# A change to a kernel

A Trainium2 kernel in Tile. Each change is traced through the code before it is run; then its result is given, and at the end why.

## The inputs

From the reference program:

~~~python
kernel_name = 'mk_adaln_attn_ffn_d1_seqx_r8_0d0b8c'
~~~

The reference program's inputs, by name, type and shape:

~~~text
x: float32 [64, 32, 512]
itok_B_0_15: int32 [64]
condB_codebook: float32 [64]
L0_cond_weights: float32 [16, 32, 32]
L0_attn_Wq: float32 [512, 4096]
L0_attn_bq: float32 [4096]
L0_attn_Wk: float32 [512, 4096]
L0_attn_bk: float32 [4096]
L0_attn_Wv: float32 [512, 4096]
L0_attn_bv: float32 [4096]
L0_attn_Wo: float32 [4096, 512]
L0_attn_bo: float32 [512]
L0_attn_gq: float32 [4096]
L0_attn_gk: float32 [4096]
L0_cond2_weight: float32 [512, 512]
L0_cond2_scale_log: float32 [512, 4, 1]
L0_cond2_lora_A: float32 [64, 512]
L0_cond2_lora_B: float32 [512, 64]
L0_ffn_A: float32 [8, 16, 512]
L0_ffn_B: float32 [8, 512, 16]
L0_ffn_Wr: float32 [8, 512]
L0_ffn_br: float32 [8]
~~~

## The kernel

This version passes the check below. Lines that stand in the diff are not repeated here, as marked.

~~~python
# ... lines 1 to 4 stand in the diff
from concourse.masks import make_identity
from concourse._compat import with_exitstack
F32 = mybir.dt.float32
FR = mybir.dt.float32r
I32 = mybir.dt.int32
AF = mybir.ActivationFunctionType
ALU = mybir.AluOpType
AX = mybir.AxisListType
P = 128
NB, C, T = 64, 32, 512
NTOK = NB * C
HD = 128
NH = 32
INNER = NH * HD
# ... lines 19 to 28 stand in the diff
    cp = ctx.enter_context(tc.tile_pool(name="const", bufs=1))
    big = ctx.enter_context(tc.tile_pool(name="big", bufs=1))
# ... lines 31 to 83 stand in the diff
        nc.vector.reciprocal(mx, mx)
        nc.vector.tensor_scalar(cb, cb, mx, None, ALU.mult)
        th = cp.tile([P, 63], F32, name="th")
        nc.vector.tensor_tensor(th, cb[:, 0:63], cb[:, 1:64], ALU.add)
        nc.vector.tensor_scalar(th, th, 0.5, None, ALU.mult)
        lo = cp.tile([P, 2, 64], F32, name="leaf_lo")
        hi = cp.tile([P, 2, 64], F32, name="leaf_hi")
        nc.vector.memset(lo[:, 0, 0:1], -BIG)
        nc.vector.memset(hi[:, 0, 0:1], BIG)
        n, cur = 1, 0
        while n < 64:
            span = 64 // n
            t = th[:, span // 2 - 1 :: span]
            l0, h0 = lo[:, cur, 0:n], hi[:, cur, 0:n]
            l1 = lo[:, 1 - cur, 0 : 2 * n].rearrange("p (n two) -> p two n", two=2)
            h1 = hi[:, 1 - cur, 0 : 2 * n].rearrange("p (n two) -> p two n", two=2)
            nc.vector.tensor_copy(l1[:, 0, :], l0)
            nc.vector.tensor_tensor(l1[:, 1, :], l0, t, ALU.max)
            nc.vector.tensor_tensor(h1[:, 0, :], h0, t, ALU.min)
# ... lines 103 to 389 stand in the diff
    ar = np.concatenate([a["L0_ffn_A"].reshape(128, T), a["L0_ffn_Wr"]], axis=0)
    arrays = {
        "x": a["x"],
# ... lines 393 to 404 stand in the diff
        "bt": a["L0_ffn_B"].transpose(0, 2, 1).reshape(128, T),
        "br": a["L0_ffn_br"],
    }
    nc = bacc.Bacc("TRN2", target_bir_lowering=False, num_devices=1)
    feed, args = {}, []
    for name, v in arrays.items():
        v = np.ascontiguousarray(v)
        feed[f"in_{name}"] = v
        args.append(nc.dram_tensor(f"in_{name}", v.shape, mybir.dt.from_np(v.dtype), kind="ExternalInput").ap())
    args.append(nc.dram_tensor("out_0", _OUT[0], mybir.dt.from_np(np.dtype(_OUT[1])), kind="ExternalOutput").ap())
    with tile.TileContext(nc) as tc:
        adaln_attn_ffn(tc, *args)
    r = run_bass_kernel_spmd(nc, [feed], core_ids=[0])
    return r.results[0]["out_0"]
~~~

## The check

Each version is built for the chip and then run in the instruction-level simulator with its race detector on. The run must end, and the outputs must be finite and agree with the reference within bounds. A version can fail by a data race, a semaphore race, a deadlock, NaN or inf, wrong values, a read of memory that it has not written, or a refusal by the build. The simulator fills memory that was never written with NaN and refuses most reads of bytes that still belong to an earlier tile. Tile gives a tile its slot at its first write; tiles of one tag take their slots in the order in which the code first writes them, while other ready work may be reordered; a deadlock over slots is found when the kernel is built.

## Change 1, to the kernel above

~~~diff
--- before.py
+++ after.py
@@ -1,4 +1,4 @@
-from contextlib import ExitStack
+import math
 import concourse.bass as bass
 import concourse.tile as tile
 from concourse import mybir
@@ -19,10 +19,13 @@
 NHALF = 2
 TH = NTOK // NHALF
 GH = TH // P
+NG = NTOK // P
 NBLK = TH // 512
 KC = T // P
 EPS = 1e-6
 BIG = 3.0e38
+W2K = 20
+WHL = 8
 @with_exitstack
 def adaln_attn_ffn(ctx, tc, x, itok, cbk, wcond, wqk, wvo, vecs, bo, w2, slog, lat, lbt, ar, bt, br, out):
     nc = tc.nc
@@ -31,53 +34,243 @@
     wp = ctx.enter_context(tc.tile_pool(name="wp", bufs=1))
     sp = ctx.enter_context(tc.tile_pool(name="small", bufs=1))
     pp = ctx.enter_context(tc.tile_pool(name="pp", bufs=1, space=bass.MemoryType.PSUM))
+    dp = ctx.enter_context(tc.tile_pool(name="dram", bufs=1, space=bass.MemoryType.DRAM))
     def psum(name):
-        return pp.tile([P, 512], F32, tag="mm", bufs=5, name=name)
+        return pp.tile([P, 512], F32, tag="mm", bufs=6, name=name)
     def psum2(name):
-        return pp.tile([P, 512], F32, tag="sp", bufs=3, name=name)
+        return pp.tile([P, 512], F32, tag="sp", bufs=2, name=name)
     def w2k(name, dt=F32):
-        return sp.tile([P, 512], dt, tag="w2k", bufs=11, name=name)
+        return sp.tile([P, 512], dt, tag="w2k", bufs=W2K, name=name)
+    def arena(i, dt, name):
+        return big.tile([P, 2, 512], dt, tag=f"u{i}", name=name)
+    def bcast(v, n, name, pool=cp):
+        t = pool.tile([P, n], v.dtype, name=name)
+        nc.scalar.dma_start(t, v.rearrange("(o n) -> o n", o=1).to_broadcast([P, n]))
+        return t
+    xf = x.rearrange("b c t -> (b c) t")
+    of = out.rearrange("b c t -> (b c) t")
     idx_f = cp.tile([P, NB], I32, name="idx_f")
     nc.sync.dma_start(idx_f, itok.rearrange("(o n) -> o n", o=1).to_broadcast([P, NB]))
     lane = cp.tile([P, 1], I32, name="lane")
     for j in range(4):
         nc.gpsimd.iota(lane[32 * j : 32 * j + 32, :], pattern=[[0, 1]], base=0, channel_multiplier=1)
-    idx = cp.tile([P, NTOK // P], I32, name="idx")
+    idx = cp.tile([P, NG], I32, name="idx")
     for j in range(4):
         q = slice(32 * j, 32 * j + 32)
         nc.vector.tensor_scalar(idx[q, :], idx_f.rearrange("p (g j) -> p j g", j=4)[q, j, :], float(C), None, ALU.mult)
-        nc.vector.tensor_tensor(idx[q, :], idx[q, :], lane[q, :].to_broadcast([32, NTOK // P]), ALU.add)
-    wc = cp.tile([P, NTOK // P, C], F32, name="wc")
-    for g in range(NTOK // P):
+        nc.vector.tensor_tensor(idx[q, :], idx[q, :], lane[q, :].to_broadcast([32, NG]), ALU.add)
+    wc = cp.tile([P, NG, C], F32, name="wc")
+    def gather(g):
         nc.gpsimd.indirect_dma_start(
             wc[:, g, :], None, wcond.rearrange("s c d -> (s c) d"),
             bass.IndirectOffsetOnAxis(ap=idx[:, g : g + 1], axis=0),
         )
-    vec = cp.tile([P, 5, NH], F32, name="vec")
-    nc.scalar.dma_start(vec, vecs)
-    bq, bk, bv = vec[:, 0, :], vec[:, 1, :], vec[:, 2, :]
-    gg = cp.tile([P, NH], F32, name="gg")
-    nc.vector.tensor_tensor(gg, vec[:, 3, :], vec[:, 4, :], ALU.mult)
-    ident = cp.tile([P, P], F32, name="ident")
-    make_identity(nc, ident)
-    ones = cp.tile([P, C], F32, name="ones")
-    nc.vector.memset(ones, 1.0)
-    bob = cp.tile([P, T], F32, name="bob")
-    nc.scalar.dma_start(bob, bo.rearrange("(o n) -> o n", o=1).to_broadcast([P, T]))
-    brb = cp.tile([P, 8], F32, name="brb")
-    nc.scalar.dma_start(brb, br.rearrange("(o n) -> o n", o=1).to_broadcast([P, 8]))
-    art = cp.tile([P, KC, 136], F32, name="art")
-    nc.scalar.dma_start(art, ar)
-    btt = cp.tile([P, T], F32, name="btt")
-    nc.scalar.dma_start(btt, bt)
-    bd = [cp.tile([P, 2, 4, P], F32, name=f"bd{i}") for i in range(2)]
-    for t in bd:
-        nc.gpsimd.memset(t, 0.0)
-    weff = big.tile([P, KC, T], F32, tag="weff", name="weff")
+    def split(dst_h, dst_l, src):
+        nc.scalar.copy(dst_h, src)
+        nc.vector.tensor_tensor(dst_l, src, dst_h.bitcast(F32), ALU.subtract)
+    def pair(tag, name):
+        return [big.tile([P, 2, 512], FR, tag=tag + e, name=name + e) for e in "hl"]
+    def hidden(hf, blk, A, f32s):
+        bdw = w2k(f"bdw{hf}_{blk}").rearrange("p (g t) -> p g t", g=4)
+        nc.vector.memset(bdw, 0.0)
+        xs = []
+        for g in range(4):
+            tg = hf * GH + 4 * blk + g
+            xt = w2k(f"x{tg}")
+            nc.sync.dma_start(xt, xf[tg * P : (tg + 1) * P, :])
+            xs.append(xt)
+        if hf == 0:
+            for g in range(4):
+                gather(4 * blk + g)
+        for g in range(4):
+            for j in range(4):
+                q = slice(32 * j, 32 * j + 32)
+                nc.vector.tensor_copy(bdw[q, g, q], wc[q, hf * GH + 4 * blk + g, :])
+        for k in range(2):
+            A[blk, k] = pair(f"a{blk}{k}", f"a{hf}_{blk}{k}")
+        for c in range(KC):
+            ps = psum(f"hid{hf}_{blk}_{c}")
+            for g in range(4):
+                nc.tensor.matmul(
+                    ps[:, g * P : (g + 1) * P], xs[g][:, c * P : (c + 1) * P], bdw[:, g, :], start=True, stop=True
+                )
+            f = w2k(f"hf{hf}_{blk}_{c}")
+            nc.scalar.copy(f, ps)
+            h, l = A[blk, c // 2]
+            split(h[:, c % 2, :], l[:, c % 2, :], f)
+            f32s[blk, c] = f
+    def combine(hf, A, f):
+        dst = {}
+        for i, s in enumerate(("s2", "s1", "s3", "s4")):
+            dst[s] = A[s] = [arena(2 * i + e, FR, f"{s}{hf}_{e}") for e in range(2)]
+        for k in range(2):
+            def t(name, a, b, op):
+                r = w2k(f"{name}{hf}_{k}")
+                nc.vector.tensor_tensor(r, a, b, op)
+                return r
+            s1 = t("s1", f[1, k], f[1, k + 2], ALU.add)
+            s2 = t("s2", s1, f[0, k], ALU.subtract)
+            split(dst["s2"][0][:, k, :], dst["s2"][1][:, k, :], s2)
+            split(dst["s1"][0][:, k, :], dst["s1"][1][:, k, :], s1)
+            s3 = t("s3", f[0, k], f[1, k], ALU.subtract)
+            split(dst["s3"][0][:, k, :], dst["s3"][1][:, k, :], s3)
+            s4 = t("s4", f[0, k + 2], s2, ALU.subtract)
+            split(dst["s4"][0][:, k, :], dst["s4"][1][:, k, :], s4)
+    def w_hi(name):
+        return wp.tile([P, 512], FR, tag="whi", bufs=WHL, name="h" + name)
+    def w_lo(name):
+        return wp.tile([P, 512], FR, tag="wlo", bufs=WHL, name="l" + name)
+    def w_raw(src, name):
+        raw = wp.tile([P, 7, 256], F32, tag="raw", bufs=2, name="r" + name)
+        nc.sync.dma_start(raw[:, 0:4, :], src.rearrange("p (s n) -> p s n", s=4))
+        return raw
+    def w_split(raw, sel, name):
+        n = len(range(7)[sel])
+        h, l = w_hi(name)[:, : n * 256], w_lo(name)[:, : n * 256]
+        split(h.rearrange("p (s n) -> p s n", s=n), l.rearrange("p (s n) -> p s n", s=n), raw[:, sel, :])
+        return h, l
+    def qk_weights(hf, p, i):
+        name = f"w{hf}_{p}_{i}"
+        r = w_raw(wqk[p, i], name)
+        b11, b12, b22, b21 = (r[:, s, :] for s in range(4))
+        nc.vector.tensor_tensor(r[:, 4, :], b22, b12, ALU.subtract)
+        nc.vector.tensor_tensor(b12, b12, b11, ALU.subtract)
+        nc.vector.tensor_tensor(r[:, 5, :], b22, b12, ALU.subtract)
+        nc.vector.tensor_tensor(r[:, 6, :], b21, r[:, 5, :], ALU.subtract)
+        res = {}
+        for k, (sel, prods) in enumerate((
+            (slice(0, 4, 3), (1, 2)), (slice(1, 6, 4), (5, 6)), (slice(2, 5, 2), (3, 7)), (slice(6, 7), (4,)),
+        )):
+            h, l = w_split(r, sel, f"{name}_{k}")
+            for e, prod in enumerate(prods):
+                res[prod] = (h[:, e * 256 : e * 256 + 256], l[:, e * 256 : e * 256 + 256])
+        return res
+    def mm3(ps, a, b, first, last):
+        (ah, al), (bh, bl) = a, b
+        nc.tensor.matmul(ps, al, bh, start=first, stop=False)
+        nc.tensor.matmul(ps, ah, bl, start=False, stop=False)
+        nc.tensor.matmul(ps, ah, bh, start=False, stop=last)
+    def phase_a(hf, A, first):
+        S = big.tile([P, NH // 2, 512], F32, tag="S", name=f"S{hf}")
+        sums = big.tile([P, 2, TH], F32, tag="sums", name=f"sums{hf}")
+        left = {1: A[0, 0], 2: A[0, 1], 3: A["s4"], 4: A[1, 1], 5: A["s1"], 6: A["s2"], 7: A["s3"]}
+        units = [(p, i) for p in range(NH // 2) for i in range(2)]
+        cur = first
+        prev, outs = {}, {}
+        for n, (p, i) in enumerate(units):
+            name = f"{hf}_{p}_{i}"
+            bias = (bq, bk)[i]
+            w = cur
+            def prod(k):
+                ps = psum(f"p{k}{name}")
+                for t in range(2):
+                    s = slice(t * P, t * P + P)
+                    mm3(ps, (w[k][0][:, s], w[k][1][:, s]), (left[k][0][:, t, :], left[k][1][:, t, :]), t == 0, t == 1)
+                return ps
+            def finish(e, blk, t, p=p, i=i, name=name):
+                h = 2 * p + e
+                acc = sums[:, i, blk * 512 : blk * 512 + 512]
+                if p == 0 and e == blk:
+                    nc.scalar.activation(acc, t, AF.Square)
+                else:
+                    sq = w2k(f"sq{name}_{e}_{blk}")
+                    nc.scalar.activation(sq, t, AF.Square)
+                    nc.gpsimd.tensor_tensor(acc, acc, sq, ALU.add)
+                if i == 1:
+                    nc.scalar.activation(t, t, AF.Copy, scale=gg[:, h : h + 1])
+                outs[i, e, blk] = t
+            def plus(u, ps, tag):
+                t = w2k(f"{tag}{name}")
+                nc.vector.tensor_tensor(t, u, ps, ALU.add)
+                return t
+            def result(u, ps, e, blk):
+                h = 2 * p + e
+                t = w2k(f"c{name}_{e}_{blk}")
+                nc.vector.scalar_tensor_tensor(t, ps, bias[:, h : h + 1], u, ALU.add, ALU.add)
+                finish(e, blk, t)
+            p1 = prod(1)
+            u1 = w2k(f"u1{name}")
+            nc.scalar.copy(u1, p1)
+            result(u1, prod(2), 0, 0)
+            u2 = plus(u1, prod(6), "u2")
+            if i == 0 and p > 0:
+                scores(hf, p - 1, prev, S)
+            p5 = prod(5)
+            u4 = plus(u2, p5, "u4")
+            if n + 1 < len(units):
+                cur = qk_weights(hf, *units[n + 1])
+            u3 = plus(u2, prod(7), "u3")
+            result(u3, p5, 1, 1)
+            result(u4, prod(3), 1, 0)
+            result(u3, prod(4), 0, 1)
+            if i == 1:
+                prev, outs = outs, {}
+        scores(hf, NH // 2 - 1, prev, S)
+        return S, sums
+    def scores(hf, p, outs, S):
+        ps = psum2(f"s{hf}_{p}")
+        for e in range(2):
+            for blk in range(NBLK):
+                q, k = outs[0, e, blk], outs[1, e, blk]
+                for b in range(16):
+                    j, col = b % 4, e * 256 + (4 * blk + b // 4) * 32
+                    nc.tensor.matmul(
+                        ps[32 * j : 32 * j + 32, col : col + 32], q[:, b * 32 : b * 32 + 32], k[:, b * 32 : b * 32 + 32],
+                        start=True, stop=True,
+                    )
+        nc.scalar.copy(S[:, p, :], ps)
+    def rms(hf, sums):
+        vps = psum2(f"var{hf}")
+        for g in range(GH):
+            nc.tensor.matmul(vps[:, 256 + 2 * g : 258 + 2 * g], sums[:, 0, g * P : (g + 1) * P], ones[:, 0:2], start=True, stop=True)
+        for b in range(TH // C):
+            j = b % 4
+            nc.tensor.matmul(
+                vps[32 * j : 32 * j + 32, (b // 4) * 32 : (b // 4) * 32 + 32], ones, sums[:, 1, b * 32 : b * 32 + 32],
+                start=True, stop=True,
+            )
+        n = 256 + 2 * GH
+        var, rs, t, F = (w2k(f"{s}{hf}")[:, :n] for s in ("var", "rs", "rst", "Fw"))
+        F = sp.tile([P, 256], F32, tag="F", bufs=1, name=f"F{hf}")
+        nc.vector.tensor_scalar(var, vps[:, :n], 1.0 / INNER, EPS, ALU.mult, ALU.add)
+        nc.scalar.activation(rs, var, AF.Sqrt)
+        nc.vector.reciprocal(rs, rs)
+        nc.vector.tensor_tensor(t, rs, rs, ALU.mult)
+        nc.vector.tensor_tensor(t, t, var, ALU.mult)
+        nc.vector.tensor_scalar(t, t, -0.5, 1.5, ALU.mult, ALU.add)
+        nc.vector.tensor_tensor(rs, rs, t, ALU.mult)
+        rq = rs[:, 256:n].rearrange("p (g two) -> p g two", two=2)[:, :, 0:1].to_broadcast([P, GH, 32])
+        nc.vector.tensor_tensor(
+            F.rearrange("p (g k) -> p g k", g=GH), rs[:, 0:256].rearrange("p (g k) -> p g k", g=GH), rq, ALU.mult
+        )
+        nc.vector.tensor_scalar(F, F, 1.0 / (HD ** 0.5), None, ALU.mult)
+        return F
     meff = cp.tile([P, KC, 136], F32, name="meff")
-    def quant_setup():
-        cb = cp.tile([P, 64], F32, name="cb")
-        nc.scalar.dma_start(cb, cbk.rearrange("(o n) -> o n", o=1).to_broadcast([P, 64]))
+    def exp_full(v):
+        n = v.shape[1]
+        e = lambda name, dt=F32: cp.tile([P, n], dt, name=name)
+        k, r, p, kh, a = (e(f"exp_{c}") for c in "krpha")
+        rnd = 12582912.0
+        nc.vector.tensor_scalar(v, v, -110.0, 100.0, ALU.max, ALU.min)
+        nc.vector.tensor_scalar(k, v, math.log2(math.e), rnd, ALU.mult, ALU.add)
+        nc.vector.tensor_scalar(k, k, rnd, None, ALU.subtract)
+        nc.vector.scalar_tensor_tensor(r, k, -0.693359375, v, ALU.mult, ALU.add)
+        nc.vector.scalar_tensor_tensor(r, k, 2.12194440e-4, r, ALU.mult, ALU.add)
+        nc.vector.tensor_scalar(p, r, 1.0 / 40320, None, ALU.mult)
+        for d in (5040, 720, 120, 24, 6, 2, 1):
+            nc.vector.scalar_tensor_tensor(p, p, 1.0 / d, r, ALU.add, ALU.mult)
+        nc.vector.tensor_scalar(p, p, 1.0, None, ALU.add)
+        nc.vector.tensor_scalar(kh, k, 0.5, rnd, ALU.mult, ALU.add)
+        nc.vector.tensor_scalar(kh, kh, rnd, None, ALU.subtract)
+        nc.vector.tensor_tensor(k, k, kh, ALU.subtract)
+        for i, t in enumerate((k, kh)):
+            nc.vector.tensor_scalar(a, t, 127.0, 8388608.0, ALU.add, ALU.mult)
+            bits = e(f"exp_bits{i}", I32)
+            nc.vector.tensor_copy(bits, a)
+            nc.vector.tensor_tensor(p, p, bits.bitcast(F32), ALU.mult)
+        return p
+    def quant_tables():
+        cb = bcast(cbk, 64, "cb")
         mx = cp.tile([P, 1], F32, name="cbmax")
         nc.vector.tensor_reduce(mx, cb, AX.X, ALU.max, apply_absolute_value=True)
         nc.vector.tensor_scalar(mx, mx, 1e-8, None, ALU.max)
@@ -103,287 +296,260 @@
             nc.vector.tensor_copy(h1[:, 1, :], h0)
             n, cur = 2 * n, 1 - cur
         lo, hi = lo[:, cur, :], hi[:, cur, :]
-        reach = cp.tile([P, 64], F32, name="reach")
+        reach, keep, val, last, step = (cp.tile([P, 64], F32, name=s) for s in ("reach", "keep", "val", "last", "step"))
         nc.vector.tensor_tensor(reach, lo, hi, ALU.is_lt)
-        keep = cp.tile([P, 64], F32, name="keep")
         nc.vector.tensor_scalar(keep, reach, -1.0, 1.0, ALU.mult, ALU.add)
-        val = cp.tile([P, 64], F32, name="val")
         nc.vector.tensor_tensor(val, reach, cb, ALU.mult)
-        last = cp.tile([P, 64], F32, name="last")
         nc.vector.tensor_tensor_scan(last, keep, val, 0.0, ALU.mult, ALU.add)
-        step = cp.tile([P, 64], F32, name="step")
         nc.vector.tensor_copy(step[:, 0:1], val[:, 0:1])
         nc.vector.tensor_tensor(step[:, 1:64], cb[:, 1:64], last[:, 0:63], ALU.subtract)
         nc.vector.tensor_tensor(step[:, 1:64], step[:, 1:64], reach[:, 1:64], ALU.mult)
-        sc = cp.tile([P, KC, 4], F32, name="sc")
-        nc.scalar.dma_start(sc, slog)
-        nc.scalar.activation(sc, sc, AF.Exp)
-        rsc = cp.tile([P, KC, 4], F32, name="rsc")
+        sl = cp.tile([P, 4 * KC], F32, name="sl")
+        nc.scalar.dma_start(sl, slog)
+        sc = exp_full(sl)
+        rsc = cp.tile([P, 4 * KC], F32, name="rsc")
         nc.vector.reciprocal(rsc, sc)
-        la = cp.tile([64, T], F32, name="la")
-        nc.scalar.dma_start(la, lat)
-        lb = cp.tile([64, T], F32, name="lb")
-        nc.scalar.dma_start(lb, lbt)
-        nc.scalar.dma_start(weff, w2.rearrange("(c p) i -> p c i", p=P))
-        return lo, step, sc, rsc, la, lb
-    def quant_steps():
-        lo, step, sc, rsc, la, lb = quant_setup()
+        return lo, step, sc.rearrange("p (c g) -> p c g", c=KC), rsc.rearrange("p (c g) -> p c g", c=KC)
+    def quant_steps(c):
+        lo, step, sc, rsc = tables
+        nd = arena(6, F32, f"nd{c}")
+        nrm, delta = nd[:, 0, :], nd[:, 1, :]
+        ac = arena(7, F32, f"ac{c}")
+        acc, art = ac[:, 0, :], ac[:, 1, 0:136]
+        la, lb = w2k(f"la{c}"), w2k(f"lb{c}")
+        nc.scalar.dma_start(la[0:64, :], lat)
+        nc.scalar.dma_start(lb[0:64, 0:P], lbt[:, c * P : (c + 1) * P])
+        nc.scalar.dma_start(nrm, w2[c * P : (c + 1) * P, :])
+        nc.scalar.dma_start(art, ar[:, c, :])
+        ps = psum(f"lora{c}")
+        nc.tensor.matmul(ps, lb[0:64, 0:P], la[0:64, :], start=True, stop=True)
+        nc.scalar.activation(delta, ps, AF.Copy, scale=0.5)
+        nc.vector.tensor_tensor(nrm, nrm, delta, ALU.add)
+        n3 = nrm.rearrange("p (g i) -> p g i", g=4)
+        nc.vector.tensor_tensor(n3, n3, rsc[:, c, :].unsqueeze(2).to_broadcast([P, 4, P]), ALU.mult)
         yield
+        for j in range(64):
+            if j == 0:
+                nc.vector.tensor_scalar(acc, nrm, lo[:, 0:1], step[:, 0:1], ALU.is_gt, ALU.mult)
+            else:
+                m = w2k(f"qm{c}_{j}")
+                nc.vector.tensor_scalar(m, nrm, lo[:, j : j + 1], step[:, j : j + 1], ALU.is_gt, ALU.mult)
+                nc.gpsimd.tensor_tensor(acc, acc, m, ALU.add)
+            yield
+        nc.vector.tensor_tensor(acc, acc, nrm, ALU.subtract)
+        nc.vector.tensor_tensor(acc, acc, nrm, ALU.add)
+        a3 = acc.rearrange("p (g i) -> p g i", g=4)
+        nc.vector.tensor_tensor(a3, a3, sc[:, c, :].unsqueeze(2).to_broadcast([P, 4, P]), ALU.mult)
+        nc.vector.tensor_tensor(acc, acc, delta, ALU.add)
+        yield
+        for i in range(KC):
+            ps = psum(f"meff{c}_{i}")
+            nc.tensor.matmul(ps[:, :136], acc[:, i * P : (i + 1) * P], art, start=True, stop=True)
+            if c == 0:
+                nc.scalar.copy(meff[:, i, :], ps[:, :136])
+            else:
+                nc.vector.tensor_tensor(meff[:, i, :], meff[:, i, :], ps[:, :136], ALU.add)
+            yield
+    def tail(tg, x1):
+        ps = psum(f"xt{tg}")
         for c in range(KC):
-            ps = psum(f"lora{c}")
-            nc.tensor.matmul(ps, lb[:, c * P : (c + 1) * P], la, start=True, stop=True)
-            delta = sp.tile([P, T], F32, tag="delta", bufs=1, name=f"delta{c}")
-            nc.scalar.activation(delta, ps, AF.Copy, scale=0.5)
-            nrm = sp.tile([P, T], F32, tag="nrm", bufs=1, name=f"nrm{c}")
-            nc.vector.tensor_tensor(nrm, weff[:, c, :], delta, ALU.add)
-            n3 = nrm.rearrange("p (g i) -> p g i", g=4)
-            nc.vector.tensor_tensor(n3, n3, rsc[:, c, :].unsqueeze(2).to_broadcast([P, 4, P]), ALU.mult)
-            acc = weff[:, c, :]
-            yield
-            for j in range(64):
-                if j == 0:
-                    nc.vector.tensor_scalar(acc, nrm, lo[:, 0:1], step[:, 0:1], ALU.is_gt, ALU.mult)
-                else:
-                    m = sp.tile([P, T], F32, tag="qm", bufs=2, name=f"qm{c}_{j}")
-                    nc.vector.tensor_scalar(m, nrm, lo[:, j : j + 1], step[:, j : j + 1], ALU.is_gt, ALU.mult)
-                    nc.gpsimd.tensor_tensor(acc, acc, m, ALU.add)
-                yield
-            nc.vector.tensor_tensor(acc, acc, nrm, ALU.subtract)
-            nc.vector.tensor_tensor(acc, acc, nrm, ALU.add)
-            a3 = acc.rearrange("p (g i) -> p g i", g=4)
-            nc.vector.tensor_tensor(a3, a3, sc[:, c, :].unsqueeze(2).to_broadcast([P, 4, P]), ALU.mult)
-            nc.vector.tensor_tensor(acc, acc, delta, ALU.add)
-            yield
-        for i in range(KC):
-            ps = psum(f"meff{i}")
-            for c in range(KC):
-                nc.tensor.matmul(
-                    ps[:, :136], weff[:, c, i * P : (i + 1) * P], art[:, c, :], start=(c == 0), stop=(c == KC - 1)
-                )
-            nc.scalar.copy(meff[:, i, :], ps[:, :136])
+            nc.tensor.transpose(ps[:, c * P : (c + 1) * P], x1[:, c * P : (c + 1) * P], ident)
+        x1t = w2k(f"x1t{tg}")
+        nc.scalar.copy(x1t, ps)
         yield
-    quant = quant_steps()
-    def quant_go(n):
-        for _ in range(n):
-            if next(quant, 0) == 0:
-                return
-    def split(src_dram, name):
-        raw = wp.tile([P, 512], F32, tag="raw", bufs=4, name=f"raw{name}")
-        nc.sync.dma_start(raw, src_dram)
-        hi = wp.tile([P, 512], FR, tag="whi", bufs=6, name=f"whi{name}")
-        lo = wp.tile([P, 512], FR, tag="wlo", bufs=6, name=f"wlo{name}")
-        nc.scalar.copy(hi, raw)
-        nc.vector.tensor_tensor(lo, raw, hi.bitcast(F32), ALU.subtract)
-        return hi, lo
-    def mm3(ps, a, b, k, nk):
-        (ah, al), (bh, bl) = a, b
-        nc.tensor.matmul(ps, al, bh, start=(k == 0), stop=False)
-        nc.tensor.matmul(ps, ah, bl, start=False, stop=False)
-        nc.tensor.matmul(ps, ah, bh, start=False, stop=(k == nk - 1))
-    xf = x.rearrange("b c t -> (b c) t")
-    of = out.rearrange("b c t -> (b c) t")
-    def do_half(hf):
-        base = hf * GH
-        hh = [big.tile([P, KC, 512], FR, tag=f"hh{b}", name=f"hh{hf}_{b}") for b in range(NBLK)]
-        hl = [big.tile([P, KC, 512], FR, tag=f"hl{b}", name=f"hl{hf}_{b}") for b in range(NBLK)]
-        for blk in range(NBLK):
-            bdw = w2k(f"bdw{hf}_{blk}").rearrange("p (g t) -> p g t", g=4)
-            nc.gpsimd.memset(bdw, 0.0)
+        low = psum(f"low{tg}")
+        for c in range(KC):
+            nc.tensor.matmul(low[:, :136], x1t[:, c * P : (c + 1) * P], meff[:, c, :], start=(c == 0), stop=(c == KC - 1))
+        lg = sp.tile([P, 8], F32, tag="lg", bufs=2, name=f"lg{tg}")
+        mx = sp.tile([P, 1], F32, tag="lmx", bufs=2, name=f"lmx{tg}")
+        sm = sp.tile([P, 1], F32, tag="lsm", bufs=2, name=f"lsm{tg}")
+        nc.vector.tensor_tensor(lg, low[:, 128:136], brb, ALU.add)
+        nc.vector.tensor_reduce(mx, lg, AX.X, ALU.max)
+        nc.vector.tensor_scalar(lg, lg, mx, None, ALU.subtract)
+        nc.scalar.activation(lg, lg, AF.Exp)
+        nc.vector.tensor_reduce(sm, lg, AX.X, ALU.add)
+        nc.vector.tensor_scalar(sm, sm, 1.0 / 16.0, None, ALU.mult)
+        nc.vector.reciprocal(sm, sm)
+        ls = sp.tile([P, P], F32, tag="ls", bufs=2, name=f"ls{tg}")
+        nc.vector.scalar_tensor_tensor(
+            ls.rearrange("p (h r) -> p h r", h=8), low[:, 0:128].rearrange("p (h r) -> p h r", h=8), sm,
+            lg.unsqueeze(2).to_broadcast([P, 8, 16]), ALU.mult, ALU.mult,
+        )
+        yield
+        ps = psum(f"lst{tg}")
+        nc.tensor.transpose(ps[:, :P], ls, ident)
+        lst = sp.tile([P, P], F32, tag="lst", bufs=2, name=f"lst{tg}")
+        nc.scalar.copy(lst, ps[:, :P])
+        yield
+        ps = psum(f"out{tg}")
+        nc.tensor.matmul(ps, lst, btt, start=True, stop=True)
+        o = w2k(f"o{tg}")
+        nc.vector.tensor_tensor(o, ps, x1, ALU.add)
+        nc.sync.dma_start(of[tg * P : (tg + 1) * P, :], o)
+        yield
+    def softmax(hf, g2, S, F):
+        name = f"{hf}_{g2}"
+        t = w2k(f"t{name}")
+        t3 = t.rearrange("p (h k) -> p h k", h=2)
+        nc.vector.tensor_tensor(t3, S[:, g2, :].rearrange("p (h k) -> p h k", h=2), F.unsqueeze(1).to_broadcast([P, 2, 256]), ALU.mult)
+        r = t.rearrange("p (n k) -> p n k", k=32)
+        mx = sp.tile([P, 16], F32, tag="mx", bufs=2, name=f"mx{name}")
+        nc.vector.tensor_reduce(mx, r, AX.X, ALU.max)
+        nc.gpsimd.tensor_tensor(r, r, mx.unsqueeze(2).to_broadcast([P, 16, 32]), ALU.subtract)
+        nc.scalar.activation(t, t, AF.Exp)
+        sm = sp.tile([P, 16], F32, tag="sm", bufs=2, name=f"sm{name}")
+        nc.vector.tensor_reduce(sm, r, AX.X, ALU.add)
+        nc.vector.reciprocal(sm, sm)
+        nc.gpsimd.tensor_tensor(r, r, sm.unsqueeze(2).to_broadcast([P, 16, 32]), ALU.mult)
+        return t.rearrange("p (h g k) -> p h g k", h=2, g=GH)
+    def phase_b(hf, A, S, F, side, near_end):
+        bd = [arena(i, F32, f"bd{hf}_{i}").rearrange("p i (g q) -> p i g q", g=4) for i in range(2)]
+        for t in bd:
+            nc.gpsimd.memset(t, 0.0)
+        bob = w2k(f"bo{hf}")
+        nc.scalar.dma_start(bob, bo.rearrange("(o n) -> o n", o=1).to_broadcast([P, T]))
+        xa = []
+        for i in range(GH // 2):
+            t = arena(2 + i, F32, f"xa{hf}_{i}")
+            r0 = (hf * GH + 2 * i) * P
+            nc.sync.dma_start(t, xf[r0 : r0 + 2 * P, :].rearrange("(g p) t -> p g t", p=P))
+            for g in range(2):
+                nc.gpsimd.tensor_tensor(t[:, g, :], t[:, g, :], bob, ALU.add)
+                xa.append(t[:, g, :])
+        def load_group(g2):
+            name = f"{hf}_{g2}"
+            r = w_raw(wvo[g2, 0], "v" + name)
+            vw = [w_split(r, slice(2 * i, 2 * i + 2), f"v{name}_{i}") for i in range(2)]
+            pr = softmax(hf, g2, S, F)
+            r = w_raw(wvo[g2, 1], "o" + name)
+            ow = [w_split(r, slice(2 * i, 2 * i + 2), f"o{name}_{i}") for i in range(2)]
+            return vw, ow, pr
+        def values(n, grp):
+            blk = n % NBLK
+            vw, ow, pr = grp
+            vs = []
+            for gp in range(2):
+                ps = psum(f"v{hf}_{n}_{gp}")
+                for g in range(2):
+                    tk = slice((2 * gp + g) * P, (2 * gp + g + 1) * P)
+                    for c in range(KC):
+                        ah, al = A[blk, c // 2]
+                        vh, vl = vw[c // 2]
+                        w = slice((c % 2) * 256, (c % 2) * 256 + 256)
+                        mm3(
+                            ps[:, g * 256 : (g + 1) * 256], (ah[:, c % 2, tk], al[:, c % 2, tk]), (vh[:, w], vl[:, w]),
+                            c == 0, c == KC - 1,
+                        )
+                v = w2k(f"v{hf}_{n}_{gp}")
+                nc.scalar.copy(v, ps)
+                vs.append(v)
+            bdt = bd[n % 2]
             for j in range(4):
                 q = slice(32 * j, 32 * j + 32)
-                nc.vector.tensor_copy(bdw[q, :, q], wc[q, base + 4 * blk : base + 4 * blk + 4, :])
-            xs = []
-            for g in range(4):
-                tg = base + 4 * blk + g
-                xt = w2k(f"x{tg}")
-                nc.sync.dma_start(xt, xf[tg * P : (tg + 1) * P, :])
-                xs.append(xt)
-            for c in range(KC):
-                ps = psum(f"hid{hf}_{blk}_{c}")
+                nc.vector.transpose(bdt[q, :, :, q], pr[q, :, 4 * blk : 4 * blk + 4, :])
+            return vs, bdt
+        def attend(n, vs, bdt):
+            ath = [w2k(f"ath{hf}_{n}_{i}", FR) for i in range(2)]
+            atl = [w2k(f"atl{hf}_{n}_{i}", FR) for i in range(2)]
+            for i in range(2):
+                ps = psum2(f"pv{hf}_{n}_{i}")
                 for g in range(4):
                     nc.tensor.matmul(
-                        ps[:, g * P : (g + 1) * P], xs[g][:, c * P : (c + 1) * P], bdw[:, g, :],
-                        start=True, stop=True,
+                        ps[:, g * P : (g + 1) * P], vs[g // 2][:, (g % 2) * 256 + i * P : (g % 2) * 256 + (i + 1) * P],
+                        bdt[:, i, g, :], start=True, stop=True,
                     )
-                nc.scalar.copy(hh[blk][:, c, :], ps)
-                nc.vector.tensor_tensor(hl[blk][:, c, :], ps, hh[blk][:, c, :].bitcast(F32), ALU.subtract)
-        S = big.tile([P, NH, 256], F32, tag="S", name=f"S{hf}")
-        sums = big.tile([P, 2, TH], F32, tag="sums", name=f"sums{hf}")
-        for h in range(NH):
-            ws = [split(wqk[h, :, i * 512 : i * 512 + 512], f"qk{hf}_{h}_{i}") for i in range(2)]
-            s_ps = psum2(f"s{hf}_{h}")
-            for blk in range(NBLK):
-                s = slice(blk * 512, blk * 512 + 512)
-                qk = []
+                h = 2 * (n // NBLK) + i
+                b = bv[:, h : h + 1]
+                nc.scalar.activation(ath[i], ps, AF.Identity, bias=b)
+                nc.vector.scalar_tensor_tensor(atl[i], ps, b, ath[i].bitcast(F32), ALU.add, ALU.subtract)
+            return ath, atl
+        def project(n, grp, ath, atl):
+            blk = n % NBLK
+            vw, ow, pr = grp
+            for g in range(4):
+                ps = psum(f"o{hf}_{n}_{g}")
+                tk = slice(g * P, (g + 1) * P)
                 for i in range(2):
-                    ps = psum(f"p{hf}_{h}_{blk}_{i}")
-                    for c in range(KC):
-                        w = slice(c * P, (c + 1) * P)
-                        mm3(ps, (ws[i][0][:, w], ws[i][1][:, w]), (hh[blk][:, c, :], hl[blk][:, c, :]), c, KC)
-                    t = w2k(f"qk{hf}_{h}_{blk}_{i}")
-                    b = (bq, bk)[i][:, h : h + 1]
-                    sq = w2k(f"sq{hf}_{h}_{blk}_{i}")
-                    if h == 0:
-                        sq = sums[:, i, s]
-                    if i == 0:
-                        nc.scalar.activation(t, ps, AF.Identity, bias=b)
-                    else:
-                        nc.vector.tensor_scalar(t, ps, b, gg[:, h : h + 1], ALU.add, ALU.mult)
-                    nc.scalar.activation(sq, ps, AF.Square, bias=b)
-                    if h > 0:
-                        nc.gpsimd.tensor_tensor(sums[:, i, s], sums[:, i, s], sq, ALU.add)
-                    qk.append(t)
-                for b in range(16):
-                    j, col = b % 4, (4 * blk + b // 4) * 32
-                    nc.tensor.matmul(
-                        s_ps[32 * j : 32 * j + 32, col : col + 32],
-                        qk[0][:, b * 32 : b * 32 + 32], qk[1][:, b * 32 : b * 32 + 32],
-                        start=True, stop=True,
-                    )
-            nc.vector.tensor_copy(S[:, h, :], s_ps[:, :256])
-            if hf == 0:
-                quant_go(5)
-        vps = psum(f"var{hf}")
-        for g in range(GH):
-            nc.tensor.matmul(vps[:, 256 + 2 * g : 258 + 2 * g], sums[:, 0, g * P : (g + 1) * P], ones[:, 0:2], start=True, stop=True)
-        for b in range(TH // C):
-            j = b % 4
-            nc.tensor.matmul(
-                vps[32 * j : 32 * j + 32, (b // 4) * 32 : (b // 4) * 32 + 32], ones, sums[:, 1, b * 32 : b * 32 + 32],
-                start=True, stop=True,
-            )
-        n = 256 + 2 * GH
-        var = sp.tile([P, n], F32, tag="var", bufs=1, name=f"varv{hf}")
-        nc.vector.tensor_scalar(var, vps[:, :n], 1.0 / INNER, EPS, ALU.mult, ALU.add)
-        rs = sp.tile([P, n], F32, tag="rs", bufs=1, name=f"rs{hf}")
-        nc.scalar.activation(rs, var, AF.Sqrt)
-        nc.vector.reciprocal(rs, rs)
-        t = sp.tile([P, n], F32, tag="rst", bufs=1, name=f"rst{hf}")
-        nc.vector.tensor_tensor(t, rs, rs, ALU.mult)
-        nc.vector.tensor_tensor(t, t, var, ALU.mult)
-        nc.vector.tensor_scalar(t, t, -0.5, 1.5, ALU.mult, ALU.add)
-        nc.vector.tensor_tensor(rs, rs, t, ALU.mult)
-        F = sp.tile([P, 256], F32, tag="F", bufs=1, name=f"F{hf}")
-        rq = rs[:, 256:n].rearrange("p (g two) -> p g two", two=2)[:, :, 0:1].to_broadcast([P, GH, 32])
-        nc.vector.tensor_tensor(
-            F.rearrange("p (g k) -> p g k", g=GH), rs[:, 0:256].rearrange("p (g k) -> p g k", g=GH), rq, ALU.mult
-        )
-        nc.vector.tensor_scalar(F, F, 1.0 / (HD ** 0.5), None, ALU.mult)
-        xa = big.tile([P, GH, T], F32, tag="xa", name=f"xa{hf}")
-        nc.sync.dma_start(xa, xf[base * P : (base + GH) * P, :].rearrange("(g p) t -> p g t", p=P))
-        for g in range(GH):
-            nc.gpsimd.tensor_tensor(xa[:, g, :], xa[:, g, :], bob, ALU.add)
-        def softmax(h0, name):
-            t = w2k(f"t{name}")
-            t3 = t.rearrange("p (h k) -> p h k", h=2)
-            nc.vector.tensor_tensor(t3, S[:, h0 : h0 + 2, :], F.unsqueeze(1).to_broadcast([P, 2, 256]), ALU.mult)
-            r = t.rearrange("p (n k) -> p n k", k=32)
-            mx = sp.tile([P, 16], F32, tag="mx", bufs=2, name=f"mx{name}")
-            nc.vector.tensor_reduce(mx, r, AX.X, ALU.max)
-            nc.gpsimd.tensor_tensor(r, r, mx.unsqueeze(2).to_broadcast([P, 16, 32]), ALU.subtract)
-            nc.scalar.activation(t, t, AF.Exp)
-            sm = sp.tile([P, 16], F32, tag="sm", bufs=2, name=f"sm{name}")
-            nc.vector.tensor_reduce(sm, r, AX.X, ALU.add)
-            nc.vector.reciprocal(sm, sm)
-            nc.gpsimd.tensor_tensor(r, r, sm.unsqueeze(2).to_broadcast([P, 16, 32]), ALU.mult)
-            return t.rearrange("p (h g k) -> p h g k", h=2, g=GH)
-        nbd = [0]
-        for g2 in range(NH // 2):
-            h0 = 2 * g2
-            vw = [split(wvo[g2, :, i * 512 : i * 512 + 512], f"v{hf}_{g2}_{i}") for i in range(2)]
-            ow = [split(wvo[g2, :, 1024 + i * 512 : 1536 + i * 512], f"o{hf}_{g2}_{i}") for i in range(2)]
-            pr = softmax(h0, f"{hf}_{g2}")
-            for blk in range(NBLK):
-                name = f"{hf}_{g2}_{blk}"
-                vs = []
-                for gp in range(2):
-                    ps = psum(f"v{name}_{gp}")
-                    for g in range(2):
-                        for c in range(KC):
-                            tk = slice((2 * gp + g) * P, (2 * gp + g + 1) * P)
-                            w = slice((c % 2) * 256, (c % 2) * 256 + 256)
-                            vh, vl = vw[c // 2]
-                            mm3(ps[:, g * 256 : (g + 1) * 256], (hh[blk][:, c, tk], hl[blk][:, c, tk]), (vh[:, w], vl[:, w]), c, KC)
-                    v = w2k(f"v{name}_{gp}")
-                    nc.scalar.copy(v, ps)
-                    vs.append(v)
-                bdt = bd[nbd[0] % 2]
-                nbd[0] += 1
-                for j in range(4):
-                    q = slice(32 * j, 32 * j + 32)
-                    nc.vector.transpose(bdt[q, :, :, q], pr[q, :, 4 * blk : 4 * blk + 4, :])
-                ath = [sp.tile([P, 512], FR, tag="ath", bufs=3, name=f"ath{name}_{i}") for i in range(2)]
-                atl = [sp.tile([P, 512], FR, tag="atl", bufs=3, name=f"atl{name}_{i}") for i in range(2)]
-                for i in range(2):
-                    ps = psum2(f"pv{name}_{i}")
-                    for g in range(4):
-                        nc.tensor.matmul(
-                            ps[:, g * P : (g + 1) * P], vs[g // 2][:, (g % 2) * 256 + i * P : (g % 2) * 256 + (i + 1) * P],
-                            bdt[:, i, g, :], start=True, stop=True,
-                        )
-                    b = bv[:, h0 + i : h0 + i + 1]
-                    nc.scalar.activation(ath[i], ps, AF.Identity, bias=b)
-                    nc.vector.scalar_tensor_tensor(atl[i], ps, b, ath[i].bitcast(F32), ALU.add, ALU.subtract)
-                for g in range(4):
-                    ps = psum(f"o{name}_{g}")
-                    tk = slice(g * P, (g + 1) * P)
-                    for i in range(2):
-                        mm3(ps, (ath[i][:, tk], atl[i][:, tk]), ow[i], i, 2)
-                    nc.vector.tensor_tensor(xa[:, 4 * blk + g, :], xa[:, 4 * blk + g, :], ps, ALU.add)
-                if hf == 0:
-                    quant_go(4)
-        quant_go(1000)
-        for blk in range(NBLK):
-            la_ = sp.tile([P, 4, 136], F32, tag="lowall", bufs=1, name=f"lowall{hf}_{blk}")
-            for g in range(4):
-                name = f"{hf}_{blk}_{g}"
-                xg = xa[:, 4 * blk + g, :]
-                ps = psum(f"xt{name}")
-                for c in range(KC):
-                    nc.tensor.transpose(ps[:, c * P : (c + 1) * P], xg[:, c * P : (c + 1) * P], ident)
-                x1t = w2k(f"x1t{name}")
-                nc.scalar.copy(x1t, ps)
-                ps = psum2(f"low{name}")
-                for c in range(KC):
-                    nc.tensor.matmul(ps[:, :136], x1t[:, c * P : (c + 1) * P], meff[:, c, :], start=(c == 0), stop=(c == KC - 1))
-                nc.scalar.copy(la_[:, g, :], ps[:, :136])
-            lg = sp.tile([P, 4, 8], F32, tag="lg", bufs=1, name=f"lg{hf}_{blk}")
-            nc.vector.tensor_tensor(lg, la_[:, :, 128:136], brb.unsqueeze(1).to_broadcast([P, 4, 8]), ALU.add)
-            mx = sp.tile([P, 4], F32, tag="lmx", bufs=1, name=f"lmx{hf}_{blk}")
-            nc.vector.tensor_reduce(mx, lg, AX.X, ALU.max)
-            nc.vector.tensor_tensor(lg, lg, mx.unsqueeze(2).to_broadcast([P, 4, 8]), ALU.subtract)
-            nc.scalar.activation(lg, lg, AF.Exp)
-            sm = sp.tile([P, 4], F32, tag="lsm", bufs=1, name=f"lsm{hf}_{blk}")
-            nc.vector.tensor_reduce(sm, lg, AX.X, ALU.add)
-            nc.vector.reciprocal(sm, sm)
-            nc.vector.tensor_scalar(sm, sm, 16.0, None, ALU.mult)
-            nc.vector.tensor_tensor(lg, lg, sm.unsqueeze(2).to_broadcast([P, 4, 8]), ALU.mult)
-            for g in range(4):
-                name = f"{hf}_{blk}_{g}"
-                ls = sp.tile([P, P], F32, tag="ls", bufs=2, name=f"ls{name}")
-                nc.vector.tensor_tensor(
-                    ls.rearrange("p (h r) -> p h r", h=8), la_[:, g, 0:128].rearrange("p (h r) -> p h r", h=8),
-                    lg[:, g, :].unsqueeze(2).to_broadcast([P, 8, 16]), ALU.mult,
-                )
-                ps = psum2(f"lst{name}")
-                nc.tensor.transpose(ps[:, :P], ls, ident)
-                lst = sp.tile([P, P], F32, tag="lst", bufs=2, name=f"lst{name}")
-                nc.scalar.copy(lst, ps[:, :P])
-                ps = psum(f"out{name}")
-                nc.tensor.matmul(ps, lst, btt, start=True, stop=True)
-                o = w2k(f"o{name}")
-                nc.vector.tensor_tensor(o, ps, xa[:, 4 * blk + g, :], ALU.add)
-                tg = base + 4 * blk + g
-                nc.sync.dma_start(of[tg * P : (tg + 1) * P, :], o)
-    for hf in range(NHALF):
-        do_half(hf)
+                    mm3(ps, (ath[i][:, tk], atl[i][:, tk]), ow[i], i == 0, i == 1)
+                xg = xa[4 * blk + g]
+                nc.vector.tensor_tensor(xg, xg, ps, ALU.add)
+                side(n)
+        grps = {0: load_group(0)}
+        prev = None
+        last = NBLK * NH // 2 - 1
+        for n in range(last + 1):
+            g2, blk = divmod(n, NBLK)
+            vs, bdt = values(n, grps[g2])
+            if blk == NBLK - 1 and g2 + 1 < NH // 2:
+                grps[g2 + 1] = load_group(g2 + 1)
+            near_end(n - last)
+            if prev is not None:
+                project(*prev)
+            prev = (n, grps[g2], *attend(n, vs, bdt))
+        project(*prev)
+        return xa
+    A, f32s = [{}, {}], [{}, {}]
+    hidden(0, 0, A[0], f32s[0])
+    vec = cp.tile([P, 5, NH], F32, name="vec")
+    nc.scalar.dma_start(vec, vecs)
+    bq, bk, bv = vec[:, 0, :], vec[:, 1, :], vec[:, 2, :]
+    gg = cp.tile([P, NH], F32, name="gg")
+    nc.vector.tensor_tensor(gg, vec[:, 3, :], vec[:, 4, :], ALU.mult)
+    first = [qk_weights(0, 0, 0), None]
+    hidden(0, 1, A[0], f32s[0])
+    combine(0, A[0], f32s[0])
+    for g in range(GH, NG):
+        gather(g)
+    ones = cp.tile([P, C], F32, name="ones")
+    nc.vector.memset(ones, 1.0)
+    S, sums = phase_a(0, A[0], first[0])
+    F = rms(0, sums)
+    ident = cp.tile([P, P], F32, name="ident")
+    make_identity(nc, ident)
+    brb = bcast(br, 8, "brb")
+    btt = cp.tile([P, T], F32, name="btt")
+    nc.scalar.dma_start(btt, bt)
+    tables = quant_tables()
+    def chain(*gens):
+        for g in gens:
+            yield from g
+    def go(gen, n):
+        for _ in range(n):
+            if next(gen, 0) == 0:
+                return
+    todo = chain(quant_steps(0), quant_steps(1))
+    def begin_next(n):
+        if n == 0:
+            hidden(1, 0, A[1], f32s[1])
+            first[1] = qk_weights(1, 0, 0)
+    xa = phase_b(0, A[0], S, F, lambda n: go(todo, 1 + (n % 4 == 0)), begin_next)
+    go(todo, 1000)
+    spill = dp.tile([TH, T], F32, name="x1_half")
+    for g in range(GH):
+        nc.sync.dma_start(spill[g * P : (g + 1) * P, :], xa[g])
+    hidden(1, 1, A[1], f32s[1])
+    combine(1, A[1], f32s[1])
+    S, sums = phase_a(1, A[1], first[1])
+    F = rms(1, sums)
+    def early_tail(g):
+        x1 = w2k(f"x1_{g}")
+        nc.sync.dma_start(x1, spill[g * P : (g + 1) * P, :])
+        yield from tail(g, x1)
+    todo1 = chain(quant_steps(2), quant_steps(3), *(early_tail(g) for g in range(GH)))
+    xa = phase_b(1, A[1], S, F, lambda n: go(todo1, 2 if n < 18 or n % 2 else 1), lambda n: None)
+    go(todo1, 1000)
+    for g in range(GH):
+        go(tail(GH + g, xa[g]), 10)
 _OUT = ((NB, C, T), "float32")
 def kernel(**inputs):
     import numpy as np
     import concourse.bacc as bacc
     from concourse.bass_utils import run_bass_kernel_spmd
     a = {k: np.asarray(v) for k, v in inputs.items()}
-    wq, wk = (a[f"L0_attn_W{n}"].reshape(KC, P, NH, HD).transpose(2, 1, 0, 3) for n in "qk")
+    def quads(w):
+        w = w.reshape(2, 2, P, NH // 2, 2, HD).transpose(3, 2, 0, 4, 1, 5)
+        return np.stack([w[:, :, 0, 0], w[:, :, 0, 1], w[:, :, 1, 1], w[:, :, 1, 0]], axis=2)
+    wqk = np.stack([quads(a["L0_attn_Wq"]), quads(a["L0_attn_Wk"])], axis=1).reshape(NH // 2, 2, P, 1024)
     wv = a["L0_attn_Wv"].reshape(KC, P, NH // 2, 256).transpose(2, 1, 0, 3).reshape(NH // 2, P, 1024)
     wo = a["L0_attn_Wo"].reshape(NH // 2, 2, P, T).transpose(0, 2, 1, 3).reshape(NH // 2, P, 1024)
     vecs = [a[f"L0_attn_{n}"].reshape(NH, P).T for n in ("bq", "bk", "bv", "gq", "gk")]
@@ -393,12 +559,12 @@
         "itok": a["itok_B_0_15"],
         "cbk": a["condB_codebook"],
         "wcond": a["L0_cond_weights"],
-        "wqk": np.stack([wq, wk], axis=2).reshape(NH, P, 1024),
-        "wvo": np.concatenate([wv, wo], axis=2),
+        "wqk": wqk,
+        "wvo": np.stack([wv, wo], axis=1),
         "vecs": np.stack(vecs, axis=1),
         "bo": a["L0_attn_bo"],
         "w2": a["L0_cond2_weight"],
-        "slog": a["L0_cond2_scale_log"].reshape(KC, P, 4).transpose(1, 0, 2),
+        "slog": a["L0_cond2_scale_log"].reshape(KC, P, 4).transpose(1, 0, 2).reshape(P, 16),
         "lat": a["L0_cond2_lora_A"],
         "lbt": a["L0_cond2_lora_B"].T,
         "ar": ar.T.reshape(KC, P, 136).transpose(1, 0, 2),
~~~

### Trace

1. The diff, in order.
- Imports: `math` in, `ExitStack` out. Constants `NG`=16, `W2K`=20, `WHL`=8.
- Pools: a DRAM pool; tag `mm` 5→6 banks, `sp` 3→2; `w2k` 11→20 slots; `arena` tags u0..u7.
- `hidden`/`combine`: hidden state as hi/lo pairs, plus four sums s1..s4 in the arena.
- `qk_weights`, `phase_a`: q and k by seven block products (Strassen–Winograd).
- `scores`, `rms`: one [P,512] score tile per head pair.
- `exp_full`, `quant_tables`, `quant_steps(c)`: an own exp, and quantisation per row chunk.
- `tail`, `softmax`, `phase_b`: pipelined attention and generator tails.
- Driver: half-0 result spilled to DRAM. Host: new layouts for `wqk`, `wvo`, `slog`.

2. Does SBUF fit? Bytes per partition:
- big: eight pair tags ×4096 = 32768; eight arena tags = 32768; S 16·512·4 = 32768; sums 8192. Total 106496.
- wp: whi 16384, wlo 16384, raw 2·7168 = 14336. Total 47104.
- sp: w2k 40960; F 1024; lg/lmx/lsm 192; ls/lst 2048; mx/sm 256. Total 44480.
- const: idx_f 256, lane 32, idx 64, wc 2048, vec 640, gg 128, ones 128, ident 512, brb 32, btt 2048, meff 2176, cb 256, cbmax 32, th 256, lo/hi 1024, five code tables 1280, sl 64, exp temporaries 448, rsc 64. Total 11488.
- Sum 209568 against about 208 KiB. The rest is about 3,200 bytes, so it fits. PSUM is 6+2 = 8 banks, exactly full.

3. Is the block product algebra right? `combine`: s1=f[1,k]+f[1,k+2] is A21+A22; s2=s1−A11; s3=A11−A21; s4=A12−s2. Weights: slot 4 = b22−b12 is read before `b12` is overwritten with b12−b11; slot 5 = b22−T1 = T2; slot 6 = b21−T2 = −T4. Slices: (0,3)→products 1,2; (1,5)→5,6; (2,4)→3,7; (6)→4. Left factors: A11, A12, s4, A22, s1, s2, s3. Outputs: C11=p1+p2; u2=p1+p6; u4=u2+p5; u3=u2+p7; C22=u3+p5; C12=u4+p3; C21=u3+p4, where the negated T4 supplies the minus. `result(u4, prod(3), 1, 0)` is head 1, block 0, as needed. The algebra closes.

4. Does the host layout match? `reshape(2,2,P,16,2,HD).transpose(3,2,0,4,1,5)` gives (pair, partition, K half, head, K chunk, d). Each quad is 2·128 = 256 columns, stacked b11,b12,b22,b21. `prod` slices by t·128 and pairs it with `left[k][0][:, t, :]`, chunk 2·half+t. `hidden` stores chunk c at `[c // 2]`, `c % 2`. These agree.

5. Is `sums` written before it is accumulated? For p=0 results come as (0,0), (1,1), (1,0), (0,1). The condition `p == 0 and e == blk` initialises block 0, then block 1; the next two add. Square reads `t` before the in-place gg scale, and the bias is already in `t`.

6. Does the `w2k` tag run out? In phase_a, the eight q/k tiles of a finished pair wait for `scores` in the next unit after u2; with c, u1, u2 and sq about 12 are live. At phase_b n=31: vs 2, previous ath/atl 4, then hidden(1,0) bdw 1, x 4, f 4: 15, plus transients. Four f tiles stay until combine(1); hidden(1,1) brings the total near 13, then a few sums. A phase_b steady trip has pr 2, vs 2, ath/atl up to 8, qm, x1, x1t and o: about 17. All are under 20.

7. Do the weight slots run out? phase_a holds 4 hi for `cur` and 4 for the next unit: 8. phase_b at n=1 holds group 0 (4) and loads group 1 (4): 8; at n=3 group 0's last `project(1)` already stood at n=2. At n=31 group 15 holds 4 and `first[1]` takes 4. Eight is enough, with no holder needing a ninth.

8. Are the reused big tiles free? `begin_next` runs at n−last=0, after `values(31)`, which reads block 1; block 0 was last read by `values(30)`, so `a00*`/`a01*` have no later reader. Block 1 pairs are rewritten by hidden(1,1), after phase_b. Arena: u0..u7 hold s sums through phase_a; then bd in u0,u1, xa in u2..u5, nd/ac in u6,u7. combine(1) follows `go(todo, 1000)` and the spill DMAs in the code. The release depends on every accessor, and Tile supplies the waits.

9. Do the generators finish? quant_steps yields 1+64+1+4 = 70; two give 140. `side` in half 0 gives 128+32 = 160. todo1 has 140+8·4 = 172 yields against 228. meff is initialised at c=0 and completed at c=3 before any tail in the chain. `yield` gives None, which is not equal to 0, so `go` does not stop early.

10. Is exp_full correct? k=round(v·log2e) through 1.5·2^23; r=v−k·0.693359375+k·2.1219444e-4; the Horner list ends with (p+1)·r, then +1. Exponents split into two halves of magnitude at most about 80, so (t+127)·2^23 is positive and exact in fp32. The values are finite. `tail` folds 16 as 1/(sum/16), equal to the old factor.

11. PSUM accumulation: `mm3` begins with start at t=0 and ends with stop at t=1; each group in `values` is complete before the next group's start in that bank. The Trainium skill says a start clears bits of the bank, not data, so finished columns survive. Vector operations take at most one PSUM input (`ps`, `vps` or `low`), and GpSimd operands are all SBUF.

12. Unwritten reads: raw slots 4..6 are read only in `qk_weights`, after their writes. `lb[0:64, 0:P]` and `art` are exactly the DMA'd ranges. The `Fw` tile of rms is never written or read, since `F` is rebound; with a slot taken only at first write it takes none. gathers 0..7 precede the `wc` reads in hidden(0,·), and 8..15 precede phase_a. The spill is written by eight 128-row DMAs and read back as the same rows through a tracked pool tile.

13. Weighing: no step leaves a fault. The narrowest margins are the 8 weight slots, the about 3,200 bytes of SBUF and the DRAM spill. The riskiest new access is hidden(1,0) overwriting the block-0 pairs inside phase_b; it is closed by `begin_next` acting only at n=0, after `values(31)`. The forecast is that the version passes.

Verdict before the run: it passes the check (chance of passing: 77 in 100).

### Result

The version passed the check.

## Why change 1 passed

A near version read memory that it had not written, or went out of bounds:

~~~text
RuntimeError: Attempt to read data for sbuf tensor sums0_339 (id: 66) accessed memory that's uninitialized
~~~

From that version to this one:

~~~diff
--- before.py
+++ after.py
@@ -171,5 +171,5 @@
                 h = 2 * p + e
                 acc = sums[:, i, blk * 512 : blk * 512 + 512]
-                if p == 0 and e == 0:
+                if p == 0 and e == blk:
                     nc.scalar.activation(acc, t, AF.Square)
                 else:
~~~

A place that is easy to break is the first write of `sums`, because the block products do not deliver heads in order. `phase_a` calls `result` as (e, blk) = (0,0), (1,1), (1,0), (0,1). Each `blk` owns 512 columns of `sums[:, i, ...]`, and its first result must be the one that overwrites. `if p == 0 and e == blk:` picks exactly (0,0) and (1,1), one per block and before any addition there, for q and for k.

The near version has `if p == 0 and e == 0:`. Its second call, (1,1), takes the else branch, so `nc.gpsimd.tensor_tensor(acc, acc, sq, ALU.add)` reads block 1 before any write. That matches the message: uninitialised `sums0_339`, the tile of half 0. The message does not name the instruction; it is likely that addition for the first q unit. A later (0,1) would also have overwritten the block and lost the (1,1) square (not run to that point).

The deciding rule comes from the code's call order and from the message: an accumulator's bytes must be written before the first accumulating read.

On a chip. No chip run of this version is shown, and a pass in the simulator leaves that open.

The trace in hindsight. The forecast was right. Step 5 decided it: it lists the calls as (0,0), (1,1), (1,0), (0,1) and shows the condition writing block 0, then block 1, before two additions. The near run confirms that this was the place. Recounted and holding: 209568 bytes against about 208 KiB, 8 PSUM banks, 70 yields per chunk, 160 and 228 generator steps granted by `side` (128 calls in each half), 8 weight slots. The pass settles, for the simulator, the open doubts on weight slots, the SBUF remainder, the DRAM spill and the block-0 rewrite at n=31. Step 13 named that rewrite as riskiest, while the fault shown by the near run lies at step 5's line.

To carry over. When a change reorders the results that feed an accumulator split into regions, list the calls in code order and check that the overwrite condition picks the first call of every region.
